# A change to a kernel

A Trainium2 kernel in raw Bass. Each change is traced through the code before it is run; then its result is given, and at the end why.

## The inputs

From the reference program:

~~~python
kernel_name = 'mk_decoder_preln_d2_seqx_r8_1dfb91'
~~~

The reference program's inputs, by name, type and shape:

~~~text
x: float32 [8, 128, 128]
ctx_1024: float32 [8, 128, 128]
mask_Bx1xSxS2_ik1: int32 [8, 1, 128, 128]
L0_attn_W_in: float32 [128, 128]
L0_attn_W_val: float32 [128, 128]
L0_attn_W_q: float32 [128, 128]
L0_attn_W_mix: float32 [4, 128]
L0_attn_W_rout: float32 [128, 128]
L0_attn_W_up: float32 [128, 128]
L0_attn_W_gate: float32 [128, 128]
L0_attn_W_down: float32 [128, 128]
L0_attn_logit_decay: float32 [4, 32]
L0_attn_initial_state: float32 [4, 32]
L0_xattn_Wq: float32 [128, 128]
L0_xattn_bq: float32 [128]
L0_xattn_Wk: float32 [128, 128]
L0_xattn_bk: float32 [128]
L0_xattn_Wv: float32 [128, 128]
L0_xattn_bv: float32 [128]
L0_xattn_Wo: float32 [128, 128]
L0_xattn_bo: float32 [128]
L0_ffn_router_w: float32 [16, 128]
L0_ffn_bias: float32 [16]
L0_ffn_gate_w: float32 [16, 128, 128]
L0_ffn_up_w: float32 [16, 128, 128]
L0_ffn_down_w: float32 [16, 128, 128]
L0_ffn_sh_gate_w: float32 [128, 256]
L0_ffn_sh_up_w: float32 [128, 256]
L0_ffn_sh_down_w: float32 [256, 128]
L1_attn_lt_w_in: float32 [384, 128]
L1_attn_lt_b_in: float32 [384]
L1_attn_lt_w_out: float32 [128, 128]
L1_attn_lt_b_out: float32 [128]
L1_attn_st_w_in: float32 [384, 128]
L1_attn_st_b_in: float32 [384]
L1_attn_st_w_out: float32 [128, 128]
L1_attn_st_b_out: float32 [128]
L1_attn_protos: float32 [8, 128]
L1_attn_fus_w: float32 [128, 256]
L1_attn_fus_b: float32 [128]
L1_ffn_centroids: float32 [8, 128]
L1_ffn_W1: float32 [8, 128, 512]
L1_ffn_b1: float32 [8, 512]
L1_ffn_W2: float32 [8, 512, 128]
L1_ffn_b2: float32 [8, 128]
~~~

## The kernel

This version passes the check below. Parts that the changes do not touch are left out, as marked.

~~~python
from contextlib import ExitStack
import concourse.bass as bass
from concourse import mybir
F32 = mybir.dt.float32
F16 = mybir.dt.float16
BF16 = mybir.dt.bfloat16
I32 = mybir.dt.int32
ALU = mybir.AluOpType
ACT = mybir.ActivationFunctionType
X = mybir.AxisListType.X
B, S, D = 8, 128, 128
H, HD = 16, 8
G, J = 4, 4
SLOT = 32
SPLIT_ROWS = 24
BITS = 6
MAX_SCALE = 256.0
BIG = float(2 ** 100)
# ... lines 19 to 25 left out
SEGS = 8
# ... lines 27 to 30 left out
        self.kind, self.i, self.n, self.norm = kind, i, n, norm
def one(ap):
    return ap.rearrange("p a n -> p (a n)")
def program(nc, A, out):
    ctx = ExitStack()
    with ctx:
        def sb(name, shape, dt=F32):
            return ctx.enter_context(nc.sbuf_tensor(name, shape, dt))
# ... lines 39 to 43 left out
        xn = sb("xn", [128, B, D])
        xnT_all = sb("xnT_all", [128, B * S])
        xnT = sb("xnT", [128, 2 * S])
# ... lines 47 to 52 left out
        ident_h = sb("ident_h", [128, 128], F16)
# ... lines 54 to 60 left out
        wb = sb("wb", [128, 6 * D])
        wd = sb("wd", [128, 10 * D + SEGS])
# ... lines 63 to 77 left out
        mix_rep = sb("mix_rep", [128, B, D])
        ctxT = sb("ctxT", [128, 2, 2, S])
        ctx_tok = sb("ctx_tok", [128, 2, 2, D])
        mask_in = sb("mask_in", [128, 2, 2, S], I32)
# ... lines 82 to 89 stand in the diff
        ones_pad = sb("ones_pad", [128, 160])
        qkT = sb("qkT", [128, 2, 8, S], F16)
        qmT = sb("qmT", [128, 2, G, S], F16)
# ... lines 93 to 98 stand in the diff
        longT = sb("longT", [128, 2, S])
        short = sb("short", [128, 2, D])
        shortT = sb("shortT", [128, 2, S])
        lone = sb("lone", [128, 2, 2])
        lone_x = sb("lone_x", [128, 2, D])
        seg_m = sb("seg_m", [128, 2, 4])
        seg_c = sb("seg_c", [128, 2, SEGS])
        onehot = sb("onehot", [128, 2, SEGS], F16)
        seg_cnt = sb("seg_cnt", [128, 2, SEGS])
        seg_code = sb("seg_code", [128, 2, 2 * BITS, SEGS])
        seg_bits = sb("seg_bits", [128, 2, 2 * BITS])
        masked = sb("masked", [128, 2, S])
        mask_any = sb("mask_any", [128, 2, 2])
        mask_b = sb("mask_b", [128, 2, 2, S], BF16)
        rstd_any = sb("rstd_any", [128, B])
        sg = sb("sg", [128, B, E0])
        sg_b = sb("sg_b", [128, B, E0])
        pairs = sb("pairs", [128, B * 4, 6])
        grp = sb("grp", [128, B, 4])
# ... lines 118 to 146 left out
        sc = [pb("sc0", 1024), pb("sc1", 1024)]
        bk4, bk5, bk6, bk7 = (pb(f"bk{n}", 512) for n in (4, 5, 6, 7))
        bk7h = bk7[:, :].bitcast(F16)
# ... lines 150 to 154 left out
        own = lambda a: a.rearrange("p (i c) -> p i c", c=40)[:, :, 0:HD]
        ld_x, ld_wa, ld_wb, ld_const = (sem(n) for n in ("ld_x", "ld_wa", "ld_wb", "ld_const"))
        ld_ctx_t, ld_ctx, ld_mask = ([sem(f"{n}_{k}") for k in "ab"] for n in ("ld_ctx_t", "ld_ctx", "ld_mask"))
# ... lines 158 to 162 left out
        ln_stats, ln_step, xn_done, xnT_ps, xnT_sb, x_done, x_end = (
            sem(n) for n in ("ln_stats", "ln_step", "xn_done", "xnT_ps", "xnT_sb", "x_done", "x_end"))
        (a_mix_ps, a_mix, a_mixT, a_sub, a_exp, a_proj, a_sig, a_silu, a_upd, a_scan, a_upg, a_qs, a_rs, a_read,
         a_out) = (
            sem("a_" + n) for n in ("mix_ps", "mix", "mixT", "sub", "exp", "proj", "sig", "silu", "upd", "scan",
                                    "upg", "qs", "rs", "read", "out"))
        qk_ps, v_ps, rope_m, rope_rd, qkv_sb, v_sb = (
            sem(n) for n in ("qk_ps", "v_ps", "rope_m", "rope_rd", "qkv_sb", "v_sb"))
        u_hi, u_lo, u_stack_ps, u_qkT, u_s, u_max, u_mhi, u_m, u_qm_ps, u_qmT = (
            sem("u_" + n) for n in ("hi", "lo", "stack_ps", "qkT", "s", "max", "mhi", "m", "qm_ps", "qmT"))
# ... lines 173 to 182 stand in the diff
        c_whi, c_wlo, c_gu, c_silu, c_act, c_ghi, c_glo, c_y, c_acc = (
            sem("c_" + n) for n in ("whi", "wlo", "gu", "silu", "act", "ghi", "glo", "y", "acc"))
        f_whi, f_wlo, f_h, f_gelu, f_hi_d, f_hi_a, f_lo, f_y, f_acc = (
            sem("f_" + n) for n in ("whi", "wlo", "h", "gelu", "hi_d", "hi_a", "lo", "y", "acc"))
        XN_B, XN_C, XN_D, XN_F = 8, 16, 24, 40
# ... lines 188 to 192 left out
        UNITS_D = 8
        KIND = {"cross": 0, "long": 0, "segment": 1, "given": 2}
        OUT_B = 4
        OUT_D = 6
        def cross(i):
            return Pair("cross", i, 2 * i, i)
        def long(j):
            return Pair("long", j, UNITS_D + 4 * j, j)
        def segment(j):
            return Pair("segment", j, UNITS_D + 2 + 4 * j, None)
        def given(j):
            return Pair("given", j, UNITS_D + 2 * B + 2 * j, B // 2 + j)
        def slot_of(p):
            return (4 if p.kind == "given" else 0) + 2 * (p.i % 2)
        def place(n):
# ... lines 208 to 215 stand in the diff
            return qkv[:, s, 0:D], qkv[:, s, D:2 * D], qkv[:, s, 2 * D:]
        def attention_b(stage):
# ... lines 218 to 222 left out
        def attention_de(stage):
# ... lines 224 to 226 left out
            at = lambda t: order[t] if 0 <= t < count else None
# ... lines 228 to 233 left out
        B_QK, B_V, B_O = 0, 512, 640
# ... lines 235 to 239 left out
        def _(sp):
# ... lines 241 to 246 left out
            sp.dma_start(wb[:, :], A["wb"]).then_inc(ld_wb, 16)
# ... lines 248 to 288 left out
        def _(pool):
# ... lines 290 to 304 left out
            pool.memset(k_stack[:, :, :], 0.0).then_inc(ready, 1)
# ... lines 306 to 325 left out
            heads = lambda a: a.rearrange("p (h c) -> p h c", c=HD)
            def copy_values(p, s):
                n = p.n + s
                _, _, v = parts(p, s)
                if p.kind == "cross":
                    pool.wait_ge(v_sb, n + 1)
                elif p.kind == "given":
                    pool.wait_ge(ld_ctx[p.i % 2], 16 * (p.i // 2) + 16)
                else:
                    pool.wait_ge(qkv_sb, n + 1 - UNITS_D)
                if n >= 2:
                    pool.wait_ge(u_av, n - 1)
# ... lines 338 to 348 stand in the diff
            def finish_norm(nxt):
                at = slot_of(nxt)
                rsqrt((LN_B if nxt.kind == "cross" else LN_D) + nxt.norm, 2, at=at)
                if nxt.kind == "given":
                    pool.wait_ge(e_any, 3 * nxt.i + 3)
                    pool.tensor_tensor(rstd_any[:, at:at + 2], rstd[:, at:at + 2], mask_any[:, :, 1], ALU.mult)\
                        .then_inc(e_q, 1)
            def stage(r, p, q, nxt=None, late=None, ahead=None, last=None):
# ... lines 357 to 367 stand in the diff
                    weights1_low(0, 0)
                    weights1_low(1, 1)
# ... lines 370 to 376 stand in the diff
                pool.wait_ge(c_ghi, n + 1)
                pool.tensor_tensor(gated_lo[:, k % DEPTH, :], gated[:, k % DEPTH, :], gated_hi[:, k % DEPTH, :],
# ... lines 379 to 402 left out
        def _(act):
            def evac_xT(dst, src, count):
                act.wait_ge(xnT_ps, count)
                act.activation(dst, src, ACT.Copy).then_inc(xnT_sb, 1)
# ... lines 407 to 427 left out
            def weights_high(e, count, slot):
# ... lines 429 to 432 left out
                act.activation(w0_hi[:, slot, :], w0[:, slot, :], ACT.Copy).then_inc(c_whi, 1)
            def weights1_high(e, count, slot):
# ... lines 435 to 437 left out
                act.activation(w1_hi[:, slot, :], w1[:, slot, 0:1024], ACT.Copy).then_inc(f_whi, 1)
            for e in range(DEPTH):
                weights_high(e, 1, e)
            def exp(n, half):
                act.wait_ge(u_st, 2 * n + 2 - half)
                act.activation(probs[:, n % 2, half, :], sc[half][:, :], ACT.Exp, scale=HD ** -0.5).then_inc(u_exp, 1)
            def values_in(r, s):
# ... lines 445 to 451 stand in the diff
                act.activation(qkv[:, s, :], bk5[:, 0:384], ACT.Copy).then_inc(qkv_sb, 1)
            def stacks(n, s):
                act.wait_ge(u_stack_ps, n + 1)
                act.activation(qkT[:, s, :, :].rearrange("p a b -> p (a b)"), bk7h, ACT.Copy).then_inc(u_qkT, 1)
            def stacks_m(n, s):
                act.wait_ge(u_qm_ps, n + 1)
# ... lines 458 to 465 stand in the diff
                if r and r.kind == "cross":
                    values_in(r, 0)
                if late:
                    act.wait_ge(d_shT_ps, late.i + 1)
                    act.activation(shortT[:, :, :].rearrange("p s t -> p (s t)"), bk4[:, 0:256], ACT.Copy)\
# ... lines 471 to 494 stand in the diff
                    weights1_high(0, 1, 0)
                    weights1_high(1, 1, 1)
# ... lines 497 to 503 left out
            def gated_high(n, k):
                act.wait_ge(c_act, n + 1)
                act.activation(gated_hi[:, k % DEPTH, :], gated[:, k % DEPTH, :], ACT.Copy).then_inc(c_ghi, 1)
# ... lines 507 to 558 left out
        def _(pe):
# ... lines 560 to 564 left out
            def add_bias(dst, at, width):
                pe.matmul(dst, ones_h[:, :], bias[:, at:at + width], start=True, stop=True)
# ... lines 567 to 608 left out
            def stack_T(p, s):
                n = p.n + s
                pe.wait_ge(u_lo, n + 1)
                if n >= 2:
# ... lines 613 to 623 stand in the diff
                wide = dst.rearrange("p (g q) -> p g q", g=G)
                if swap:
                    pe.matmul(wide, mask, ident_b[:, :].unsqueeze(1).to_broadcast([128, G, S]), start=True, stop=True)
                else:
                    pe.matmul(wide, ident_b[:, :], mask.unsqueeze(1).to_broadcast([128, G, S]), start=True, stop=True)
            def heads(p, s, half, rows, stationary, moving, swap):
                mask = p.kind == "given"
                if mask:
                    for jj in range(2):
                        mask_pass(sc[half][:, jj * 512:(jj + 1) * 512], mask_b[:, p.i % 2, s, :], swap)
                for g in range(G):
                    for jj in range(2):
                        r = slice(32 * (2 * half + jj), 32 * (2 * half + jj) + rows)
                        mm = pe.matmul(sc[half][:, jj * 512 + g * 128:jj * 512 + (g + 1) * 128],
                                       stationary(r, g), moving(r, g), start=not mask, stop=True,
                                       skip_group_check=mask)
                return mm
            def scores(p, s, half):
                n = p.n + s
                rows = SPLIT_ROWS + BITS if p.kind == "segment" else SPLIT_ROWS
# ... lines 644 to 649 stand in the diff
                    pe.wait_ge(u_exp, 2 * n - 1)
                heads(p, s, half, rows, lambda r, g: qkT[r, s, g, :], lambda r, g: qkT[r, s, 4 + g, :],
                      False).then_inc(u_s, 1)
            def scores_T(q, s, half, more):
                n = q.n + s
                pe.wait_ge(u_qmT, n + 1)
                if half == 0 and more:
                    pe.wait_ge(u_max, 2 * n + 3)
# ... lines 658 to 669 stand in the diff
                for i in (2 * half + 1, 2 * half):
                    for g in range(G):
                        c = slice((i % 2 * G + g) * 128, (i % 2 * G + g + 1) * 128)
# ... lines 673 to 687 stand in the diff
                if half == 0:
                    mm.then_inc(u_av, 1)
            def normed(r):
                if r.kind == "cross":
                    if r.i:
                        pe.wait_ge(rope_rd, r.n)
                    transposes(bk5[:, 0:256], XN_B + r.n, 2, at=slot_of(r))
                else:
                    if r.i:
                        pe.wait_ge(qkv_sb, 4 * r.i)
                    transposes(bk5[:, 0:256], XN_D + 2 * r.norm, 2, at=slot_of(r))
            def inputs(r, s, q):
                if r.kind == "cross":
                    pe.wait_ge(ld_ctx_t[r.i % 2], 16 * (r.i // 2) + 16)
                    pe.wait_ge(xnT_sb, XT_B + r.i + 1)
                    if s == 1:
                        pe.wait_ge(rope_rd, r.n + 1)
                    context = ctxT[:, r.i % 2, s, :]
                    add_bias(bk5[:, :], B_QK, 512)
                    out_q = bk5[:, :].rearrange("p (a b c) -> p a b c", a=2, b=2)
                    for k, lhs in enumerate((xnT[:, s * S:(s + 1) * S], context)):
                        mm = pe.matmul(out_q[:, :, k, :], lhs,
# ... lines 710 to 722 stand in the diff
                    if s == 1 or r.kind == "segment":
                        pe.wait_ge(qkv_sb, r.n + s - UNITS_D)
# ... lines 725 to 747 stand in the diff
                        pe.wait_ge(x_end, q.i)
                    for s in range(2):
                        mm = pe.transpose(bk4[:, 256 + 128 * s:384 + 128 * s], aoT[:, 2, s, :], ident[:, :])
                    mm.then_inc(given_ps, 1)
                if q.kind == "cross":
                    pe.wait_ge(x_done, 2 + q.i)
                    for s in range(2):
                        dst = bk4[:, 256 + 128 * s:384 + 128 * s]
                        add_bias(dst, B_O, 128)
                        mm = pe.matmul(dst, aoT[:, 0, s, :], wb[:, 5 * D:], start=False, stop=True,
                                       skip_group_check=True)
                    mm.then_inc(o_ps, 1)
            def late_projections(late, r):
# ... lines 761 to 767 stand in the diff
                    dst = bk4[:, 256 + 128 * s:384 + 128 * s]
                    add_bias(dst, B_STO, 128)
                    mm = pe.matmul(dst, aoT[:, 1, s, :], wd[:, 7 * D:8 * D], start=False, stop=True,
                                   skip_group_check=True)
                mm.then_inc(d_short_ps, 1)
            def late_transposes(late):
                pe.wait_ge(d_short, late.i + 1)
                pe.wait_ge(d_long, late.i + 1)
                for s in range(2):
                    mm = pe.transpose(bk4[:, 128 * s:128 * s + 128], short[:, s, :], ident[:, :])
                mm.then_inc(d_shT_ps, 1)
            def late_fusion(late):
                pe.wait_ge(d_shT, late.i + 1)
                for s in range(2):
                    dst = bk4[:, 256 + 128 * s:384 + 128 * s]
                    add_bias(dst, B_FUS, 128)
                    pe.matmul(dst, longT[:, s, :], wd[:, 8 * D:9 * D], start=False, stop=False,
                              skip_group_check=True)
                    mm = pe.matmul(dst, shortT[:, s, :], wd[:, 9 * D:10 * D], start=False, stop=True,
# ... lines 787 to 840 stand in the diff
            pe.wait_ge(made, 4)
# ... lines 842 to 911 left out
            def mixed(n, k, first):
# ... lines 913 to 917 left out
                for b in range(HALF):
                    t = slice(b * 128, (b + 1) * 128)
                    dst = (bk4, bk5)[h][:, t]
                    for fc in range(FC1):
                        c = slice(512 + fc * 128, 512 + (fc + 1) * 128)
                        pe.matmul(dst, hid_hi[:, h, fc, t], w1_hi[:, slot, c], start=b == 0 and fc == 0, stop=False,
                                  skip_group_check=True)
                        pe.matmul(dst, hid_hi[:, h, fc, t], w1_lo[:, slot, c], start=False, stop=False,
                                  skip_group_check=True)
# ... lines 927 to 969 left out
        def _(dve):
# ... lines 971 to 1024 left out
            for h in range(2):
                t = slice(h * 512, (h + 1) * 512)
                dve.wait_ge(a_silu, h + 1)
                dve.tensor_tensor(cand[:, t], cand[:, t], wg[:, t], ALU.mult).then_inc(a_upd, 1)
            for h in range(2):
# ... lines 1030 to 1037 left out
                dve.tensor_tensor(wg[:, t], (bank_a, bank_b)[h], states[:, t], ALU.mult).then_inc(a_qs, 1)
                dve.wait_ge(a_proj, 9 + h)
                dve.wait_ge(a_silu, 3 + h)
                dve.tensor_tensor(local_gate[:, t], (bank_c, bank_d)[h], local_gate[:, t], ALU.mult).then_inc(a_upg, 1)
                dve.wait_ge(a_mixT, 1)
                dve.wait_ge(a_rs, h + 1)
                dve.tensor_tensor(states[:, t], (bk6, bk7)[h][:, :], wg[:, t], ALU.mult).then_inc(a_read, 1)
            for h in range(2):
                xs = x_all[:, HALF * h:HALF * (h + 1), :].rearrange("p b d -> p (b d)")
                dve.wait_ge(a_out, h + 1)
                dve.tensor_tensor(xs, (bk4, bk5)[h][:, :], xs, ALU.add).then_inc(x_done, 1)
                if h == 0:
# ... lines 1050 to 1072 stand in the diff
                dve.wait_ge(u_mhi, n + 1)
                dve.scalar_tensor_tensor(slots[:, :, :, top + 1], m, -1.0 / MAX_SCALE, slots[:, :, :, top],
                                         ALU.mult, ALU.subtract).then_inc(u_m, 1)
            def normalise(q, s):
# ... lines 1077 to 1084 left out
                dve.tensor_tensor(aoT[:, KIND[q.kind], s, :], AV, inv_sum[:, s, :], ALU.mult).then_inc(u_norm, 1)
            def rotate(p, s):
# ... lines 1087 to 1097 stand in the diff
                each = lambda a: a.unsqueeze(2).to_broadcast([128, 2, SEGS])
# ... lines 1099 to 1111 stand in the diff
                code = small[:, 24:].rearrange("p (c e) -> p c e", e=SEGS)
                for s in range(2):
# ... lines 1114 to 1146 stand in the diff
                if i:
                    dve.wait_ge(e_mask, i)
                dve.tensor_scalar(masked[:, :, :], mask_in[:, i % 2, :, :], 0, None, ALU.is_equal).then_inc(e_any, 1)
                dve.wait_ge(e_any, 3 * i + 1)
# ... lines 1151 to 1163 stand in the diff
                    dve.wait_ge(o_ps, q.i + 1)
                    dve.tensor_tensor(both(q.i), at, both(q.i), ALU.add).then_inc(x_done, 1)
                elif q.kind == "given":
                    dve.wait_ge(given_ps, q.i + 1)
                    dve.tensor_tensor(both(q.i), at, both(q.i), ALU.add).then_inc(x_end, 1)
                elif q.kind == "segment":
                    dve.wait_ge(o_ps, OUT_B + q.i + 1)
# ... lines 1171 to 1176 stand in the diff
                op.then_inc(d_short, 1)
            def low_part(ffn, h):
                t = slice(h * 512, (h + 1) * 512)
                dve.wait_ge(x_hi, X_HI[ffn] + h + 1)
# ... lines 1181 to 1200 stand in the diff
                    dve.wait_ge(x_done, OUT_D + nxt.i + 1)
                norm_stats(2 * nxt.i, 2, (LN_B if nxt.kind == "cross" else LN_D) + nxt.norm, at=slot_of(nxt))
            def stage(r, p, q, nxt=None, late=None, ahead=None, last=None):
                if p:
# ... lines 1205 to 1219 stand in the diff
                    if ahead == LN_C:
                        dve.wait_ge(x_done, 4)
# ... lines 1222 to 1227 left out
                    maxima(p, 1, 0)
                if late:
# ... lines 1230 to 1235 stand in the diff
                    norm_apply(0, 4, ahead, at=4)
                if nxt and late:
                    start_norm(nxt)
                if nxt:
                    at, scale = slot_of(nxt), rstd
                    if nxt.kind == "given":
# ... lines 1242 to 1257 stand in the diff
                    if last == LN_C:
                        dve.wait_ge(x_done, 5)
# ... lines 1260 to 1267 left out
            dve.wait_ge(x_done, 2 + B // 2)
# ... lines 1269 to 1276 left out
            def top(k, values, rest, width):
# ... lines 1278 to 1310 left out
            def route_groups():
                other = grp[:, :, :].unsqueeze(2).to_broadcast([128, B, 4, 4])
                own = grp[:, :, :].unsqueeze(3).to_broadcast([128, B, 4, 4])
# ... lines 1314 to 1467 left out
~~~

## The check

Each version is built for the chip and then run in the instruction-level simulator with its race detector on. The run must end, and the outputs must be finite and agree with the reference within bounds. A version can fail by a data race, a semaphore race, a deadlock, NaN or inf, wrong values, a read of memory that it has not written, or a refusal by the build. The simulator fills memory that was never written with NaN and refuses most reads of bytes that still belong to an earlier tile. The race detector takes semaphore waits and drains, with what follows from them, as order. Queue order serves between TensorE's matmuls and transposes, except in the row-tile case below; on another engine it does not order a compute instruction's write after an earlier compute instruction's read, whatever the distance. It also counts as data races, when nothing orders them, two engines on one PSUM bank and 32-partition quadrant, reads included; two matmuls from different row tiles of one tiling mode into one bank and quadrant; and two Pool instructions in which different Q7 cores both read or both write the same 16 partitions, the cores being counted from each operand's start partition. A wait on an engine's compute instruction covers its earlier compute instructions. Most reads of SBUF or PSUM bytes last written under another tensor's name are refused, padding included.

## Change 1, to the kernel above

~~~diff
--- before.py
+++ after.py
@@ -82,8 +82,6 @@
         qkv = sb("qkv", [128, 2, 3 * D])
         rope_c = sb("rope_c", [128, 2, 2 * D])
         rope_s = sb("rope_s", [128, 2, 2 * D])
-        q_stack = sb("q_stack", [128, 2, H * SLOT], F16)
-        k_stack = sb("k_stack", [128, 2, H * SLOT], F16)
         q_seg = sb("q_seg", [128, 2, H * SLOT], F16)
         k_seg = sb("k_seg", [128, 2, H * SLOT], F16)
         v_pad = sb("v_pad", [128, 2, G, 160])
@@ -93,6 +91,7 @@
         smax = sb("smax", [128, 2, H])
         probs = sb("probs", [128, 2, 2, 1024])
         p_hi = sb("p_hi", [128, 2, 2, 1024], F16)
+        q_stack, k_stack = (p_hi[:, k, :, :].rearrange("p h (n c) -> p (h n) c", c=H * SLOT) for k in range(2))
         p_lo = sb("p_lo", [128, 2, 2, 1024], F16)
         inv_sum = sb("inv_sum", [128, 2, S])
         aoT = sb("aoT", [128, 3, 2, S])
@@ -173,10 +172,10 @@
         u_st, u_exp, u_vpad, u_av, u_rsum, u_norm = (
             sem("u_" + n) for n in ("st", "exp", "vpad", "av", "rsum", "norm"))
         o_ps, given_ps = (sem(n) for n in ("o_ps", "given_ps"))
-        (d_seg_ps, d_onehot, d_bits_m, d_bits, d_cnt_ps, d_long, d_short_ps, d_lx, d_short, d_shT_ps,
+        (d_seg_ps, d_onehot, d_bits_m, d_bits, d_cnt_ps, d_long, d_short_ps, d_lx, d_alone, d_short, d_shT_ps,
          d_shT, e_mask, e_q, e_any) = (
             sem(n) for n in ("d_seg_ps", "d_onehot", "d_bits_m", "d_bits", "d_cnt_ps", "d_long",
-                             "d_short_ps", "d_lx", "d_short", "d_shT_ps", "d_shT", "e_mask", "e_q", "e_any"))
+                             "d_short_ps", "d_lx", "d_alone", "d_short", "d_shT_ps", "d_shT", "e_mask", "e_q", "e_any"))
         r_ps, r_low, r_exp, r_gates, gT_ps, gT_sb, b2_ps, chained = (
             sem(n) for n in ("r_ps", "r_low", "r_exp", "r_gates", "gT_ps", "gT_sb", "b2_ps", "chained"))
         x_hi, x_lo = sem("x_hi"), sem("x_lo")
@@ -208,8 +207,11 @@
             return (n % 2, n // 2) if n < 4 else (n // 2, n % 2)
         def last_of_half(n):
             return max((m for m in range(n) if place(m)[1] == place(n)[1]), default=None)
-        def stacks_of(p):
-            return (q_seg, k_seg, SPLIT_ROWS + BITS) if p.kind == "segment" else (q_stack, k_stack, SPLIT_ROWS)
+        def stacks_of(p, s):
+            if p.kind == "segment":
+                return q_seg[:, s, :], k_seg[:, s, :], SPLIT_ROWS + BITS
+            at = 2 * (p.i % 2) + s
+            return q_stack[:, at, :], k_stack[:, at, :], SPLIT_ROWS
         def parts(p, s):
             if p.kind == "given":
                 return xn[:, slot_of(p) + s, :], ctx_tok[:, p.i % 2, s, :], ctx_tok[:, p.i % 2, s, :]
@@ -338,11 +340,57 @@
                 pool.sem_inc(wait_held_p, 1)
                 pool.tensor_copy(v_pad[:, s, :, :].rearrange("p g (i c) -> p g i c", c=40)[:, :, :, 0:HD],
                                  v.rearrange("p (g i c) -> p g i c", g=G, c=HD)).then_inc(u_vpad, 1)
+            def split_high(p, s):
+                n = p.n + s
+                q, k, _ = parts(p, s)
+                q_all, k_all, _ = stacks_of(p, s)
+                qs = q_all.rearrange("p (h a c) -> p h a c", a=4, c=HD)
+                ks = k_all.rearrange("p (h a c) -> p h a c", a=4, c=HD)
+                twice = lambda a: heads(a).unsqueeze(2).to_broadcast([128, H, 2, HD])
+                if p.kind == "cross":
+                    pool.wait_ge(rope_rd, n + 1)
+                    pool.tensor_tensor(qkv[:, s, 0:2 * D], rope_c[:, s, :], rope_s[:, s, :], ALU.add).then_inc(rope_m, 1)
+                    pool.wait_ge(rope_m, n + 1)
+                elif p.kind == "given":
+                    pool.wait_ge(ld_ctx[p.i % 2], 16 * (p.i // 2) + 16)
+                    pool.wait_ge(xn_done, XN_D + 2 * p.norm + s + 1)
+                else:
+                    pool.wait_ge(qkv_sb, n + 1 - UNITS_D)
+                if n >= 4:
+                    pool.wait_ge(u_qm_ps, n - 3)
+                pool.tensor_copy(qs[:, :, 0:2, :], twice(q))
+                pool.tensor_copy(ks[:, :, 0:3:2, :], twice(k)).then_inc(u_hi, 1)
+            def segment_rows(p):
+                pool.wait_ge(d_bits_m, p.i + 1)
+                for k, stack in enumerate((q_seg, k_seg)):
+                    for s in range(2):
+                        row = stack[:, s, :].rearrange("p (h c) -> p h c", c=SLOT)[:, :, SPLIT_ROWS:SPLIT_ROWS + BITS]
+                        op = pool.tensor_copy(row, seg_bits[:, s:s + 1, k * BITS:(k + 1) * BITS]
+                                             .to_broadcast([128, H, BITS]))
+                op.then_inc(d_bits, 1)
+            def alone(p):
+                i = p.i
+                pool.wait_ge(d_lx, 7 * i + 7)
+                if i:
+                    pool.wait_ge(d_short, i)
+                pool.tensor_scalar(lone[:, :, 0], seg_m[:, :, 2], 1.0, None, ALU.is_equal)
+                pool.tensor_scalar(lone[:, :, 1], seg_m[:, :, 2], 1.0, None, ALU.is_gt).then_inc(d_alone, 1)
+                pool.wait_ge(d_alone, 2 * i + 1)
+                for s in range(2):
+                    op = pool.tensor_scalar(lone_x[:, s, :], xn[:, slot_of(p) + s, :], lone[:, s, 0:1], None, ALU.mult)
+                op.then_inc(d_alone, 1)
+            def inputs_given(p):
+                i = p.i
+                pool.wait_ge(e_any, 3 * i + 3)
+                for s in range(2):
+                    op = pool.tensor_scalar(mask_b[:, i % 2, s, :], masked[:, s, :], mask_any[:, s, 1:2], -BIG, ALU.mult,
+                                            ALU.mult)
+                op.then_inc(e_mask, 1)
             def split_low(r, s):
-                q_all, k_all, _ = stacks_of(r)
+                q_all, k_all, _ = stacks_of(r, s)
                 qq, kk, _ = parts(r, s)
-                qs = q_all[:, s, :].rearrange("p (h c) -> p h c", c=SLOT)
-                ks = k_all[:, s, :].rearrange("p (h c) -> p h c", c=SLOT)
+                qs = q_all.rearrange("p (h c) -> p h c", c=SLOT)
+                ks = k_all.rearrange("p (h c) -> p h c", c=SLOT)
                 pool.wait_ge(u_hi, r.n + s + 1)
                 pool.tensor_tensor(qs[:, :, 16:24], heads(qq), qs[:, :, 0:8], ALU.subtract)
                 pool.tensor_tensor(ks[:, :, 8:16], heads(kk), ks[:, :, 0:8], ALU.subtract).then_inc(u_lo, 1)
@@ -357,11 +405,16 @@
                 if p:
                     copy_values(p, 0)
                 if r:
+                    if r.kind == "segment":
+                        segment_rows(r)
+                    split_high(r, 0)
                     split_low(r, 0)
                 if nxt and not late:
                     finish_norm(nxt)
                 if p:
                     copy_values(p, 1)
+                if r and r.kind == "given":
+                    inputs_given(r)
                 if ahead:
                     rsqrt(ahead, 4, at=4)
                 if ahead == LN_F:
@@ -370,7 +423,10 @@
                 if nxt and late:
                     finish_norm(nxt)
                 if r:
+                    split_high(r, 1)
                     split_low(r, 1)
+                if r and r.kind == "segment":
+                    alone(r)
             rsqrt(LN_B, 2)
             attention_b(stage)
             def gated_low(n, k):
@@ -445,7 +501,7 @@
                 if r.n >= 2:
                     act.wait_ge(u_vpad, r.n - 1 + s)
                 act.wait_ge(v_ps, r.n + s + 1)
-                act.activation(qkv[:, s, 2 * D:], bk6[:, 384:512], ACT.Copy).then_inc(v_sb, 1)
+                act.activation(qkv[:, s, 2 * D:], bk4[:, 0:128], ACT.Copy).then_inc(v_sb, 1)
             def inputs(r, s):
                 act.wait_ge(u_vpad, r.n - 1 + s)
                 act.wait_ge(qk_ps, r.n + s + 1)
@@ -458,8 +514,13 @@
                 act.activation(qmT[:, s, :, :].rearrange("p a b -> p (a b)"), bk7h[:, 0:512], ACT.Copy)\
                    .then_inc(u_qmT, 1)
             def stage(r, p, q, nxt=None, late=None, ahead=None, last=None):
+                own = r and r.kind in ("long", "segment")
                 if r and r.kind in ("cross", "long"):
                     evac_xT(xnT[:, :], bk5[:, 0:256], (XT_B if r.kind == "cross" else XT_D) + r.i + 1)
+                if q:
+                    stacks_m(q.n + 1, 1)
+                if own:
+                    inputs(r, 0)
                 if q:
                     exp(q.n + 1, 1)
                     exp(q.n + 1, 0)
@@ -471,24 +532,20 @@
                        .then_inc(d_shT, 1)
                 if p:
                     stacks(p.n + 1, 1)
-                if r and r.kind in ("long", "segment"):
-                    inputs(r, 0)
-                if p:
                     stacks_m(p.n, 0)
+                if own:
+                    inputs(r, 1)
+                if p:
                     exp(p.n, 1)
                     exp(p.n, 0)
+                if r and r.kind == "cross":
+                    values_in(r, 1)
                 if r:
-                    if r.kind == "cross":
-                        values_in(r, 1)
                     stacks(r.n, 0)
-                    if r.kind in ("long", "segment"):
-                        inputs(r, 1)
                 if q and q.kind == "segment":
                     act.wait_ge(d_short_ps, q.i + 1)
                     act.activation(longT[:, :, :].rearrange("p s t -> p (s t)"), bk4[:, 0:256], ACT.Identity,
                                    bias=lt_bo[:, 0:1]).then_inc(d_long, 1)
-                if p:
-                    stacks_m(p.n + 1, 1)
                 if ahead:
                     evac_parts(ahead, 0)
                 if ahead == LN_F:
@@ -613,11 +670,11 @@
                     pe.wait_ge(u_qmT, n - 1)
                 if s == 0 and p.kind == "segment":
                     pe.wait_ge(d_bits, p.i + 1)
-                q_all, k_all, _ = stacks_of(p)
+                q_all, k_all, _ = stacks_of(p, s)
                 for g in range(G):
-                    pe.transpose(bk7h[:, g * 128:(g + 1) * 128], q_all[:, s, g * 128:(g + 1) * 128], ident_h[:, :])
+                    pe.transpose(bk7h[:, g * 128:(g + 1) * 128], q_all[:, g * 128:(g + 1) * 128], ident_h[:, :])
                 for g in range(G):
-                    mm = pe.transpose(bk7h[:, 512 + g * 128:640 + g * 128], k_all[:, s, g * 128:(g + 1) * 128],
+                    mm = pe.transpose(bk7h[:, 512 + g * 128:640 + g * 128], k_all[:, g * 128:(g + 1) * 128],
                                       ident_h[:, :])
                 mm.then_inc(u_stack_ps, 1)
             def mask_pass(dst, mask, swap):
@@ -644,6 +701,8 @@
                 pe.wait_ge(u_qkT, n + 1)
                 if p.kind == "given":
                     pe.wait_ge(e_mask, p.i + 1)
+                if half == 0 and n >= 1:
+                    pe.wait_ge(u_max, 2 * n - 1)
                 if half == 0 and n >= 2:
                     pe.wait_ge(u_exp, 2 * n - 2)
                 if half == 1 and n >= 1:
@@ -658,12 +717,12 @@
                 heads(q, s, half, SLOT, lambda r, g: qkT[r, s, 4 + g, :], lambda r, g: qmT[r, s, g, :],
                       True).then_inc(u_st, 1)
             def stack_maxima(p, s, following):
-                n, q_all = p.n + s, stacks_of(p)[0]
+                n, q_all = p.n + s, stacks_of(p, s)[0]
                 pe.wait_ge(u_m, n + 1)
                 if following:
                     pe.wait_ge(u_qkT, n + 2)
                 for g in range(G):
-                    mm = pe.transpose(bk7h[:, g * 128:(g + 1) * 128], q_all[:, s, g * 128:(g + 1) * 128],
+                    mm = pe.transpose(bk7h[:, g * 128:(g + 1) * 128], q_all[:, g * 128:(g + 1) * 128],
                                       ident_h[:, :])
                 mm.then_inc(u_qm_ps, 1)
             def products(s, half, dst, table):
@@ -673,15 +732,13 @@
                         mm = pe.matmul(dst[32 * g:32 * g + 32, :], table(g, 32 * i), probs[:, s, half, c],
                                        start=dst is AV and i == J - 1, stop=i == 0, skip_group_check=True)
                 return mm
-            def values(n, s, half, r):
+            def values(n, s, half):
                 own_v = lambda g, at: v_pad[:, s, g, at:at + 32]
                 own_one = lambda g, at: ones_pad[:, at:at + 32]
                 if half == 1:
                     pe.wait_ge(u_vpad, n + 1)
                     if n >= 1:
                         pe.wait_ge(u_norm, n)
-                    if r and r.kind == "cross":
-                        pe.wait_ge(v_sb, r.n + 2 - s)
                 pe.wait_ge(u_exp, 2 * n + 2 - half)
                 products(s, half, AV, own_v)
                 mm = products(s, half, SUMS, own_one)
@@ -710,13 +767,6 @@
                                        wb[:, 2 * k * D:2 * (k + 1) * D].rearrange("p (a c) -> p a c", a=2),
                                        start=False, stop=True, skip_group_check=True)
                     mm.then_inc(qk_ps, 1)
-                    if s == 1:
-                        pe.wait_ge(v_sb, r.n + 1)
-                    if q:
-                        pe.wait_ge(u_norm, q.n + 1 + s)
-                    add_bias(bk6[:, 384:512], B_V, 128)
-                    pe.matmul(bk6[:, 384:512], context, wb[:, 4 * D:5 * D], start=False, stop=True,
-                              skip_group_check=True).then_inc(v_ps, 1)
                 elif r.kind in ("long", "segment"):
                     at, bias = (0, B_LT) if r.kind == "long" else (3, B_ST)
                     pe.wait_ge(xnT_sb, XT_D + r.i + 1)
@@ -725,23 +775,33 @@
                     add_bias(bk5[:, 0:384], bias, 384)
                     pe.matmul(bk5[:, 0:384], xnT[:, s * S:(s + 1) * S], wd[:, at * D:(at + 3) * D],
                               start=False, stop=True, skip_group_check=True).then_inc(qk_ps, 1)
-                    if s == 1 and r.kind == "long":
-                        if r.i >= 1:
-                            pe.wait_ge(d_lx, 9 * r.i - 3)
-                        if r.i >= 2:
-                            pe.wait_ge(x_done, OUT_D + r.i - 1)
-                        for k in range(2):
-                            mm = pe.matmul(bk4[:, 384 + 8 * k:392 + 8 * k], xnT[:, k * S:(k + 1) * S], wd[:, 10 * D:],
-                                           start=True, stop=True)
-                        mm.then_inc(d_seg_ps, 1)
+            def values_of(r, s, q):
+                if s == 1:
+                    pe.wait_ge(v_sb, r.n + 1)
+                elif q:
+                    pe.wait_ge(x_done, 2 + q.i)
+                add_bias(bk4[:, 0:128], B_V, 128)
+                pe.matmul(bk4[:, 0:128], ctxT[:, r.i % 2, s, :], wb[:, 4 * D:5 * D], start=False, stop=True,
+                          skip_group_check=True).then_inc(v_ps, 1)
+            def logits_of_segments(r):
+                if r.i >= 1:
+                    pe.wait_ge(d_lx, 7 * r.i - 1)
+                if r.i >= 2:
+                    pe.wait_ge(x_done, OUT_D + r.i - 1)
+                for k in range(2):
+                    mm = pe.matmul(bk4[:, 384 + 8 * k:392 + 8 * k], xnT[:, k * S:(k + 1) * S], wd[:, 10 * D:],
+                                   start=True, stop=True)
+                mm.then_inc(d_seg_ps, 1)
             def segments(r):
                 pe.wait_ge(d_onehot, r.i + 1)
                 for s in range(2):
                     mm = pe.matmul(bk4[:, 400 + 8 * s:408 + 8 * s], ones_f[:, :], onehot[:, s, :],
                                    start=True, stop=True)
                 mm.then_inc(d_cnt_ps, 1)
-            def outputs(q):
+            def outputs(q, r):
                 pe.wait_ge(u_norm, q.n + 2)
+                if r and r.kind == "cross":
+                    pe.wait_ge(v_sb, r.n + 2)
                 if q.kind == "given":
                     pe.wait_ge(x_done, OUT_D + B // 2)
                     if q.i:
@@ -761,7 +821,7 @@
                 pe.wait_ge(u_norm, late.n + 2)
                 pe.wait_ge(x_done, OUT_D + late.i)
                 if r.kind == "segment":
-                    pe.wait_ge(d_lx, 9 * r.i + 6)
+                    pe.wait_ge(d_lx, 7 * r.i + 6)
                 pe.matmul(bk4[:, 0:256], wd[:, 6 * D:7 * D], aoT[:, 0, :, :].rearrange("p s t -> p (s t)"),
                           start=True, stop=True)
                 for s in range(2):
@@ -787,54 +847,62 @@
                                    skip_group_check=True)
                 mm.then_inc(o_ps, 1)
             def stage(r, p, q, nxt=None, late=None, ahead=None, last=None):
+                plain = not r or r.kind == "given"
+                if q and plain:
+                    stack_maxima(q, 1, p)
                 if p:
                     scores(p, 0, 0)
                 if r and r.kind in ("cross", "long"):
                     normed(r)
+                if q and not plain:
+                    stack_maxima(q, 1, p)
+                if not plain:
+                    inputs(r, 0, q)
                 if q:
                     scores_T(q, 1, 1, p)
+                    scores_T(q, 1, 0, p)
                 if p:
                     stack_T(p, 1)
                 if late:
                     late_transposes(late)
-                if r and r.kind != "cross":
-                    inputs(r, 0, q)
-                if q:
-                    scores_T(q, 1, 0, p)
                 if p:
                     scores(p, 0, 1)
                 if r and r.kind == "cross":
-                    inputs(r, 0, q)
+                    values_of(r, 0, q)
                 if r and r.kind == "segment":
                     segments(r)
                 if q:
-                    values(q.n + 1, 1, 1, r)
-                    values(q.n + 1, 1, 0, r)
-                if p:
-                    stack_maxima(p, 0, True)
+                    values(q.n + 1, 1, 1)
+                    values(q.n + 1, 1, 0)
                 if late:
                     late_fusion(late)
+                if p and plain:
+                    stack_maxima(p, 0, True)
                 if p:
                     scores(p, 1, 0)
+                if p and not plain:
+                    stack_maxima(p, 0, True)
+                if not plain:
+                    inputs(r, 1, q)
+                if p:
                     scores_T(p, 0, 1, True)
+                    scores_T(p, 0, 0, True)
                 if r:
                     stack_T(r, 0)
-                    if r.kind != "cross":
-                        inputs(r, 1, q)
-                if p:
-                    scores_T(p, 0, 0, True)
+                if p:
                     scores(p, 1, 1)
                 if r and r.kind == "cross":
-                    inputs(r, 1, q)
-                if p:
-                    values(p.n, 0, 1, r)
+                    values_of(r, 1, q)
+                if r and r.kind == "long":
+                    logits_of_segments(r)
+                if p:
+                    values(p.n, 0, 1)
                 if q and q.kind == "segment":
                     late_projections(q, r)
                 elif q and q.kind != "long":
-                    outputs(q)
-                if p:
-                    values(p.n, 0, 0, r)
-                    stack_maxima(p, 1, r)
+                    outputs(q, r)
+                if p:
+                    values(p.n, 0, 0)
                 if ahead:
                     transposes(bk5[:, :], XN_OF[ahead], 4, at=4)
             pe.wait_ge(ready, 4)
@@ -1050,23 +1118,14 @@
                     dve.wait_ge(x_done, 1)
                     norm_stats(0, 2, LN_B)
             dve.wait_ge(x_done, 2)
-            heads_of = lambda a: a.rearrange("p (h c) -> p h c", c=HD)
-            def split_high(p, s):
-                q, k, _ = parts(p, s)
-                q_all, k_all, _ = stacks_of(p)
-                qs = q_all[:, s, :].rearrange("p (h a c) -> p h a c", a=4, c=HD)
-                ks = k_all[:, s, :].rearrange("p (h a c) -> p h a c", a=4, c=HD)
-                twice = lambda a: heads_of(a).unsqueeze(2).to_broadcast([128, H, 2, HD])
-                dve.tensor_copy(qs[:, :, 0:2, :], twice(q))
-                dve.tensor_copy(ks[:, :, 0:3:2, :], twice(k)).then_inc(u_hi, 1)
             def maxima(p, s, half):
-                n, (q_all, _, top) = p.n + s, stacks_of(p)
+                n, (q_all, _, top) = p.n + s, stacks_of(p, s)
                 dve.wait_ge(u_s, 2 * n + half + 1)
                 dve.tensor_reduce(smax[:, s, 8 * half:8 * half + 8],
                                   sc[half][:, :].rearrange("p (h k) -> p h k", k=S), X, ALU.max).then_inc(u_max, 1)
                 if half == 0:
                     return
-                slots = q_all[:, s, :].rearrange("p (g j c) -> p g j c", g=G, c=SLOT)
+                slots = q_all.rearrange("p (g j c) -> p g j c", g=G, c=SLOT)
                 m = smax[:, s, :].rearrange("p (j g) -> p g j", j=J)
                 dve.wait_ge(u_max, 2 * n + 2)
                 dve.tensor_scalar(slots[:, :, :, top], m, -1.0 / MAX_SCALE, None, ALU.mult).then_inc(u_mhi, 1)
@@ -1087,11 +1146,9 @@
                 n = p.n + s
                 dve.wait_ge(qk_ps, n + 1)
                 if n >= 2:
-                    dve.wait_ge(u_lo, n - 1)
+                    dve.wait_ge(rope_m, n - 1)
                 dve.tensor_tensor(rope_c[:, s, :], bk5[:, 0:256], rope[:, 0:256], ALU.mult)
                 dve.tensor_tensor(rope_s[:, s, :], bk5[:, 256:512], rope[:, 256:512], ALU.mult).then_inc(rope_rd, 1)
-                dve.wait_ge(rope_rd, n + 1)
-                dve.tensor_tensor(qkv[:, s, 0:2 * D], rope_c[:, s, :], rope_s[:, s, :], ALU.add).then_inc(rope_m, 1)
             def inputs_segment(p):
                 i = p.i
                 logits = bk4[:, 384:400].rearrange("p (s e) -> p s e", s=2)
@@ -1099,13 +1156,13 @@
                 falling = small[:, 0:SEGS].unsqueeze(1).to_broadcast([128, 2, SEGS])
                 dve.wait_ge(d_seg_ps, i + 1)
                 dve.tensor_reduce(seg_m[:, :, 0], logits, X, ALU.max).then_inc(d_lx, 1)
-                dve.wait_ge(d_lx, 9 * i + 1)
+                dve.wait_ge(d_lx, 7 * i + 1)
                 dve.tensor_tensor(seg_c[:, :, :], logits, each(seg_m[:, :, 0]), ALU.is_equal).then_inc(d_lx, 1)
-                dve.wait_ge(d_lx, 9 * i + 2)
+                dve.wait_ge(d_lx, 7 * i + 2)
                 dve.tensor_tensor(seg_c[:, :, :], seg_c[:, :, :], falling, ALU.mult).then_inc(d_lx, 1)
-                dve.wait_ge(d_lx, 9 * i + 3)
+                dve.wait_ge(d_lx, 7 * i + 3)
                 dve.tensor_reduce(seg_m[:, :, 1], seg_c[:, :, :], X, ALU.max).then_inc(d_lx, 1)
-                dve.wait_ge(d_lx, 9 * i + 4)
+                dve.wait_ge(d_lx, 7 * i + 4)
                 dve.tensor_tensor(onehot[:, :, :], seg_c[:, :, :], each(seg_m[:, :, 1]), ALU.is_equal)\
                    .then_inc(d_onehot, 1)
                 dve.wait_ge(d_onehot, i + 1)
@@ -1114,33 +1171,18 @@
                     op = dve.tensor_tensor(seg_code[:, s, :, :], code,
                                            onehot[:, s:s + 1, :].to_broadcast([128, 2 * BITS, SEGS]), ALU.mult)
                 op.then_inc(d_lx, 1)
-                dve.wait_ge(d_lx, 9 * i + 5)
+                dve.wait_ge(d_lx, 7 * i + 5)
                 dve.tensor_reduce(seg_bits[:, :, :].rearrange("p s c -> p (s c)"),
                                   seg_code[:, :, :, :].rearrange("p s c e -> p (s c) e"), X, ALU.add).then_inc(d_bits_m, 1)
-            def segment_rows(p):
-                dve.wait_ge(d_bits_m, p.i + 1)
-                for k, stack in enumerate((q_seg, k_seg)):
-                    for s in range(2):
-                        row = stack[:, s, :].rearrange("p (h c) -> p h c", c=SLOT)[:, :, SPLIT_ROWS:SPLIT_ROWS + BITS]
-                        op = dve.tensor_copy(row, seg_bits[:, s:s + 1, k * BITS:(k + 1) * BITS]
-                                             .to_broadcast([128, H, BITS]))
-                op.then_inc(d_bits, 1)
             def counts(p):
                 i = p.i
                 in_each = bk4[:, 400:416].rearrange("p (s e) -> p s e", s=2)
                 dve.wait_ge(d_cnt_ps, i + 1)
+                if i:
+                    dve.wait_ge(d_alone, 2 * i - 1)
                 dve.tensor_tensor(seg_cnt[:, :, :], in_each, onehot[:, :, :], ALU.mult).then_inc(d_lx, 1)
-                dve.wait_ge(d_lx, 9 * i + 6)
+                dve.wait_ge(d_lx, 7 * i + 6)
                 dve.tensor_reduce(seg_m[:, :, 2], seg_cnt[:, :, :], X, ALU.add).then_inc(d_lx, 1)
-            def alone(p):
-                i = p.i
-                dve.wait_ge(d_lx, 9 * i + 7)
-                dve.tensor_scalar(lone[:, :, 0], seg_m[:, :, 2], 1.0, None, ALU.is_equal)
-                dve.tensor_scalar(lone[:, :, 1], seg_m[:, :, 2], 1.0, None, ALU.not_equal).then_inc(d_lx, 1)
-                dve.wait_ge(d_lx, 9 * i + 8)
-                for s in range(2):
-                    op = dve.tensor_scalar(lone_x[:, s, :], xn[:, slot_of(p) + s, :], lone[:, s, 0:1], None, ALU.mult)
-                op.then_inc(d_lx, 1)
             def masks_given(p):
                 i = p.i
                 dve.wait_ge(ld_mask[i % 2], 16 * (i // 2) + 16)
@@ -1151,13 +1193,6 @@
                 dve.tensor_reduce(mask_any[:, :, 0], masked[:, :, :], X, ALU.min).then_inc(e_any, 1)
                 dve.wait_ge(e_any, 3 * i + 2)
                 dve.tensor_scalar(mask_any[:, :, 1], mask_any[:, :, 0], 0.0, None, ALU.is_equal).then_inc(e_any, 1)
-            def inputs_given(p):
-                i = p.i
-                dve.wait_ge(e_any, 3 * i + 3)
-                for s in range(2):
-                    op = dve.tensor_scalar(mask_b[:, i % 2, s, :], masked[:, s, :], mask_any[:, s, 1:2], -BIG, ALU.mult,
-                                           ALU.mult)
-                op.then_inc(e_mask, 1)
             def outputs(q):
                 at = bk4[:, 256:512].rearrange("p (s d) -> p s d", s=2)
                 if q.kind == "cross":
@@ -1171,6 +1206,7 @@
                     dve.tensor_tensor(both(q.i), at, both(q.i), ALU.add).then_inc(x_done, 1)
             def short_rows(q):
                 dve.wait_ge(d_long, q.i + 1)
+                dve.wait_ge(d_alone, 2 * q.i + 2)
                 for s in range(2):
                     op = dve.scalar_tensor_tensor(short[:, s, :], bk4[:, 256 + 128 * s:384 + 128 * s],
                                                   lone[:, s, 1:2], lone_x[:, s, :], ALU.mult, ALU.add)
@@ -1181,20 +1217,6 @@
                 dve.tensor_tensor(xT_lo[:, t], xnT_all[:, t], xT_hi[:, t], ALU.subtract).then_inc(x_lo, 1)
             def both(i):
                 return x_all[:, 2 * i:2 * i + 2, :]
-            def inputs_high(r, s):
-                n = r.n + s
-                if r.kind == "cross":
-                    rotate(r, s)
-                    dve.wait_ge(rope_m, n + 1)
-                elif r.kind == "given":
-                    dve.wait_ge(ld_ctx[r.i % 2], 16 * (r.i // 2) + 16)
-                    dve.wait_ge(xn_done, XN_D + 2 * r.norm + s + 1)
-                else:
-                    dve.wait_ge(qkv_sb, n + 1 - UNITS_D)
-                if n >= 2:
-                    back = 2 if r.kind == "cross" or r.kind == "given" and r.i or n < UNITS_D + 2 else 4
-                    dve.wait_ge(u_qm_ps, n - back + 1)
-                split_high(r, s)
             def start_norm(nxt):
                 if nxt.kind == "given":
                     masks_given(nxt)
@@ -1205,15 +1227,12 @@
                     maxima(p, 0, 0)
                 if q:
                     normalise(q, 0)
+                if r and r.kind == "cross":
+                    rotate(r, 0)
                 if p:
                     maxima(p, 0, 1)
-                if r:
-                    inputs_high(r, 0)
                 if r and r.kind == "segment":
-                    segment_rows(r)
                     counts(r)
-                if r and r.kind == "given":
-                    inputs_given(r)
                 if nxt and not late:
                     start_norm(nxt)
                 if ahead:
@@ -1230,6 +1249,8 @@
                     outputs(late)
                 if q:
                     normalise(q, 1)
+                if r and r.kind == "cross":
+                    rotate(r, 1)
                 if p:
                     maxima(p, 1, 1)
                 if ahead:
@@ -1242,16 +1263,10 @@
                         dve.wait_ge(e_q, nxt.i + 1)
                         scale = rstd_any
                     norm_apply(2 * nxt.i, 2, (LN_B if nxt.kind == "cross" else LN_D) + nxt.norm, at=at, scale=scale)
-                if r:
-                    inputs_high(r, 1)
                 if r and r.kind == "long":
                     inputs_segment(segment(r.i))
                 if q and q.kind == "segment":
                     short_rows(q)
-                if r and r.kind == "segment":
-                    if q:
-                        dve.wait_ge(d_short, q.i + 1)
-                    alone(r)
                 if q and q.kind in ("cross", "given"):
                     outputs(q)
                 if last:
~~~

### Trace

1. Hunks in the diff's order.
 - q_stack and k_stack stop being tensors and become views of p_hi, each [128, 4, 512].
 - A semaphore d_alone is added.
 - stacks_of takes s and picks stack slot 2*(i%2)+s.
 - Pool gains split_high, segment_rows, alone and inputs_given. split_low uses the new slots. Pool's stage calls the new functions.
 - ACT reads V from bk4[0:128] instead of bk6, and its stage is reordered (stacks_m(q.n+1) first).
 - PE: stack slots change, scores gains a u_max wait, V and segment logits move out of inputs, outputs waits v_sb, the d_lx period goes from 9 to 7, the stage is reordered.
 - DVE loses split_high, the rotation's add, segment_rows, alone, inputs_given and inputs_high. counts and short_rows gain d_alone waits.

2. Shape of the views. `p_hi[:, k, :, :]` is [128, 2, 1024]; with c = 512, "(h n)" gives 4 slots of 512 F16. The slot index 2*(i%2)+s lies in 0..3, so it stays inside. `pool.memset(k_stack[:, :, :], 0.0)` still spans all four slots. Other users of p_hi are not in the printed lines, so whether another phase writes it cannot be settled here.

3. Is a stack slot overwritten while still read? split_high waits `u_qm_ps, n - 3`, so unit n-4 has finished stack_maxima.
 - Cross: slot n%4, so n-4 is the previous user.
 - Long j=0 (n=8, slot 0): the previous user is cross 2 (n=4), and a count of 5 covers unit 4.
 - Given 0 (n=24, slot 0): the previous user is long 2 (n=16), covered by 21.
 - Segment slots repeat every 4 units.
 stack_maxima(n-4) follows u_m(n-4), which follows PE's stack_T and Pool's u_lo. Pool's own earlier reads are ordered too.

4. Pool now writes qkv[:, s, 0:2D] for cross, and Pool's split_low of unit n-2 read it. Queue order does not serve there. Is there a chain? PE's stack_T(n-2) waits u_lo n-1. inputs for unit n comes later on PE and increments qk_ps; DVE's rotate waits that and increments rope_rd; Pool does `pool.wait_ge(rope_rd, n + 1)`. This holds for s=0 (stack_T in the stage before) and for s=1 (stack_T(p,1) before inputs(r,1)). rope_c is protected by `dve.wait_ge(rope_m, n - 1)`.

5. V in bk4. The PSUM page of the Trainium skill says that two engines in one bank and quadrant collide even at disjoint columns. At s=0 with q, PE waits x_done 2+q.i, so DVE has finished outputs of q.i-1. At s=1 it waits v_sb r.n+1. outputs(q, r) waits v_sb r.n+2. In the second stage (cross 1, no q) no v_sb wait is printed ahead of the s=0 product. There scores(p,0,0) waits u_qkT p.n+1, and ACT's stacks(r.n,0) follows values_in(r,1), so the read of V is covered. Each bias and product pair is issued consecutively, so the start flag damages no open group.

6. Counters. d_lx per segment: four in the logit chain, one for the code product, two in counts, which makes 7. Waits on 7i+6, 7i+7 and 7i-1 agree. d_alone gains 2 per segment: counts i waits 2i-1, short_rows waits 2i+2. alone(i) waits d_short i, and of d_alone short_rows(i-1) needs only 2i, from a previous stage. That is acyclic.

7. lone_x on Pool reads xn, and DVE later overwrites the slot for long i+2. That norm_apply needs the rstd which Pool's finish_norm makes after alone(i), in a later stage. Ordered.

8. PE, ACT and bk7 order. stack_T and stack_maxima keep their old alternation: maxima p.n-1, stack p.n+1, maxima p.n, stack r.n. ACT's stacks_m(q.n+1), stacks(p.n+1), stacks_m(p.n), stacks(r.n) match it. sc[0] for scores(n) waits exp of n-2; scores_T(n-1,0) waits maxima of unit n. No cycle in a cross stage.

9. Now inputs_given, moved from DVE to Pool. In Pool's stage the order is: copy_values(p,0), split_high/split_low(r,0), then `if nxt and not late: finish_norm(nxt)`, then copy_values(p,1), then `if r and r.kind == "given": inputs_given(r)`. What does finish_norm wait for? For a given nxt: `pool.wait_ge(e_any, 3 * nxt.i + 3)`. Those increments come from DVE's masks_given(nxt), which has `if i: dve.wait_ge(e_mask, i)` ahead of the first of them. e_mask is now incremented only by Pool's inputs_given.

10. Real numbers. Unit numbers put the order at long 0, segment 0, ..., long 3, segment 3 (t=0..7), given 0..3 (t=8..11). late follows a segment as q (t=3,5,7,9), so t=4,6,8,10; the lines setting nxt and late are left out, but slot use and xn_done fit nxt as the next pair.
 - t=8: r=given 0, nxt=given 1, late=segment 2. finish_norm takes the later place, after inputs_given(given 0). e_mask reaches 1 and DVE goes on.
 - t=9: r=given 1, nxt=given 2, no late. Pool's finish_norm(given 2) waits e_any 9. e_any stands at 6. DVE's start_norm calls masks_given(2), which waits e_mask 2. e_mask stands at 1; the second increment is inputs_given(given 1), behind Pool's blocked wait.

11. Can anything else free it? DVE's removed inputs_given ran just before start_norm(nxt), and no other printed line increments e_mask. With late on the other parity, t=8 or t=10 would meet the same cycle, since late cannot be set in all three stages. The cycle is Pool to DVE to Pool, independent of timing.

12. Weighing. The stack, rotation, V and segment moves hold on the printed waits. The p_hi aliasing stays open, because its other users are unseen. The given phase has a certain cycle: Pool waits e_any 9, DVE waits e_mask 2, and the increment sits behind Pool's wait. The forecast is a deadlock in the stage of given 1.

Verdict before the run: it deadlocks (chance of passing: 4 in 100).

### Result

The version failed with a data race.

~~~text
RaceCondition: Single-core race (core 0)
WRITE(q_seg) without proper synchronization with prior op READ(q_seg) which is PE instruction #1677, but this WRITE is only synchronized with PE instructions through #1668.
Prior Instruction I-3353 :  PE Matmult wait:S[u_qkT]>=13 out=[dt.float16@bk7_set:[[1024, 128], [1, 128]]] in=[dt.float16@ident_h_set:[[128, 128], [1, 128]], dt.float16@q_seg_set+512:[[1024, 128], [1, 128]]] start_tensor_calc=True stop_tensor_calc=True is_transpose=True tile_size=(128, 128) tile_position=(0, 0) 
Current Instruction I-499 :  PL TensorCopy out=[dt.float16@q_seg_set+536:[[1024, 128], [32, 16], [1, 6]]] in=[dt.float32@seg_bits_set+12:[[24, 128], [0, 16], [1, 6]]] 
~~~

## Trying a fix

The READ is PE's `stack_maxima` of unit 11, segment 0 with s=1: its wait `u_qkT` >= 13 is n + 2. The WRITE, instruction I-499, is Pool's `segment_rows` for segment 1: `q_seg` offset 536 is 512 + 24, also s=1. `segment_rows` fills both s slots before `split_high(r, 0)`, whose `n - 3` is 11 and covers only unit 10. Unit 11 is awaited only later, after `segment_rows`. Step 3 checked the copies, not these rows. The change's bare `pool.wait_ge(d_bits_m, p.i + 1)` set it off. The repair must await both previous segment units: count `p.n - 2`, 12 here. No other printed writer spans both stack slots. Steps 9 to 11 hold on a second fault, the later `e_mask` cycle; the non-late `finish_norm` therefore moves behind `inputs_given`.

~~~diff
--- before.py
+++ after.py
@@ -363,4 +363,6 @@
             def segment_rows(p):
                 pool.wait_ge(d_bits_m, p.i + 1)
+                if p.i:
+                    pool.wait_ge(u_qm_ps, p.n - 2)
                 for k, stack in enumerate((q_seg, k_seg)):
                     for s in range(2):
@@ -410,10 +412,10 @@
                     split_high(r, 0)
                     split_low(r, 0)
-                if nxt and not late:
-                    finish_norm(nxt)
                 if p:
                     copy_values(p, 1)
                 if r and r.kind == "given":
                     inputs_given(r)
+                if nxt and not late:
+                    finish_norm(nxt)
                 if ahead:
                     rsqrt(ahead, 4, at=4)
~~~

Count 12 comes from `stack_maxima(q, 1, p)`, which PE runs before `inputs(r, 0, q)`, so Pool can reach it. `inputs_given` stays behind `copy_values(p, 1)`, whose `u_av` wait protects `mask_b` from `scores_T(q, 1, 0)`. Moving `finish_norm` delays only DVE's `norm_apply`, and the values that Pool then awaits need nothing after `start_norm`. Open risks are the unseen users of `p_hi` and races past segment 1. Passing is more likely than not. Chance of passing: 72 in 100.

The patched version passed the check.

The run confirms that both hunks together pass in the simulator, not on a chip. The count 12 cures the race; no run tested the `finish_norm` move alone, and its need rests on left-out lines that set `nxt` and `late`. That move holds back cross and long norms as well; it could be limited to a given `nxt`. "No other printed writer spans both stack slots" is false: the start-up `pool.memset(k_stack[:, :, :], 0.0)` does. "delays only DVE's `norm_apply`" is false too: `short_rows` and `outputs(q)` follow it.

## Why change 1 failed

The rule, from the check and the Trainium skill's overview of independent engines: a write needs an order, by semaphore waits or drains, after another engine's earlier read of the same bytes. Before the change, DVE's `u_s` wait in `maxima(p, 0, 1)` covered PE's earlier `stack_maxima(p, 1, r)`.

An increment must not stand behind a wait that needs it. DVE formerly ran `inputs_given(r)` before `start_norm(nxt)`.

A chip can be harmed: the transpose could take segment 1's bits into segment 0's scores.

The trace in hindsight. Step 3 went wrong. Its "Segment slots repeat every 4 units" is true, but it credited `split_high`'s wait to all stack writes and did not check `segment_rows` as a writer of its own. The printed order in Pool's stage, with `stack_maxima(q, 1, p)` now in the later PE stage, showed the gap. Step 12's claim that the segment moves hold is therefore false.

The cycle of steps 9 to 11 was never reached in a run, since the race in the segment stages comes first. It is likely real: where `finish_norm` runs without `late`, it precedes `inputs_given`. Step 12 called it certain, although the choice of `nxt` and `late` lies in omitted lines. The patched version does not have it: `inputs_given(r)` now stands ahead of `finish_norm(nxt)`.

To carry over. When a write moves to another engine and its reader moves to a later stage, check each writer of the buffer separately, with every slot it touches, against the last read of that slot. A wait inside a neighbouring function that runs afterwards does not serve.
